# A change to a kernel

A Trainium2 kernel in Tile for eight cores. Each change is traced through the code before it is run; then its result is given, and at the end why.

## The inputs

From the reference program:

~~~python
kernel_name = 'mk_seq_postln_d1_jaxref_r4_e8e2b7'
~~~

The reference program's inputs, by name, type and shape, before any split over the cores:

~~~text
L0_attn_x: bfloat16 [8, 512, 256]
L0_attn_Wk: bfloat16 [256, 256]
L0_attn_Wq: bfloat16 [256, 256]
L0_attn_Wv: bfloat16 [256, 256]
L0_attn_Wo: bfloat16 [256, 256]
L0_attn_bo: bfloat16 [256]
L0_attn_kln_g: bfloat16 [16]
L0_attn_kln_b: bfloat16 [16]
L0_attn_qln_g: bfloat16 [16]
L0_attn_qln_b: bfloat16 [16]
L0_ffn_router_w: bfloat16 [8, 256]
L0_ffn_router_b: bfloat16 [8]
L0_ffn_temperature: bfloat16 [1]
L0_ffn_wg: bfloat16 [8, 256, 512]
L0_ffn_wp: bfloat16 [8, 256, 512]
L0_ffn_wo: bfloat16 [8, 512, 256]
~~~

## The kernel

This version passes the check below.

~~~python
import concourse.bass as bass
import concourse.tile as tile
from concourse import mybir
F32 = mybir.dt.float32
BF = mybir.dt.bfloat16
I32 = mybir.dt.int32
ALU = mybir.AluOpType
ACTF = mybir.ActivationFunctionType
AX = mybir.AxisListType
EPS = 1e-5
def input_shard_spec():
    return {"L0_attn_x": (("core_a", "core_b", "hbm"), None, None)}
def kernel(tc, ins, outs):
    nc = tc.nc
    out = outs[0]
    x_d = ins["L0_attn_x"]
    with (
        tc.sbuf_pool(name="const", bufs=1) as cp,
        tc.sbuf_pool(name="wts", bufs=1) as wp_,
        tc.sbuf_pool(name="act", bufs=1) as ap_,
        tc.sbuf_pool(name="work", bufs=3) as wk,
        tc.psum_pool(name="ps_s", bufs=2) as ps_s,
        tc.psum_pool(name="ps_a", bufs=1) as ps_a,
        tc.psum_pool(name="ps_m", bufs=1) as ps_m,
        tc.psum_pool(name="ps_o", bufs=2) as ps_o,
        tc.manual_schedule(engines={mybir.EngineType.PE, mybir.EngineType.DVE, mybir.EngineType.Activation, mybir.EngineType.Pool}),
    ):
        nc.scalar.preload_act_table_set("natural_log_exp_and_others")
        x_tok = ap_.tile([128, 4, 256], BF, name="x_tok")
        Wsb = {n: wp_.tile([128, 2, 256], BF, name=f"sb_{n}") for n in ("Wk", "Wq", "Wv", "Wo")}
        def load_w(eng, n):
            eng.dma_start(out=Wsb[n][:], in_=ins["L0_attn_" + n].rearrange("(b p) e -> p b e", p=128))
        p4 = cp.tile([16, 4], BF, name="p4")
        def load_p(eng, i):
            n = ("qln_g", "qln_b", "kln_g", "kln_b")[i]
            eng.dma_start(out=p4[:, i:i + 1], in_=ins["L0_attn_" + n].rearrange("(d o) -> d o", o=1))
        for hf in range(2):
            nc.sync.dma_start(out=x_tok[:, 2 * hf:2 * hf + 2], in_=x_d[0, 256 * hf:256 * hf + 256].rearrange("(b p) e -> p b e", p=128))
        load_w(nc.scalar, "Wk")
        load_w(nc.scalar, "Wq")
        load_p(nc.sync, 0)
        load_p(nc.sync, 1)
        load_p(nc.scalar, 2)
        load_p(nc.scalar, 3)
        load_w(nc.sync, "Wv")
        load_w(nc.sync, "Wo")
        rwb = cp.tile([8, 256], BF, name="rwb")
        nc.sync.dma_start(out=rwb[:], in_=ins["L0_ffn_router_w"][:, :])
        bo_b = cp.tile([128, 256], BF, name="bo_b")
        nc.sync.dma_start(out=bo_b[:], in_=ins["L0_attn_bo"][:].partition_broadcast(128))
        rb_b = cp.tile([128, 8], BF, name="rb_b")
        nc.sync.dma_start(out=rb_b[:], in_=ins["L0_ffn_router_b"][:].partition_broadcast(128))
        tmp_b = cp.tile([128, 1], BF, name="tmp_b")
        nc.sync.dma_start(out=tmp_b[:], in_=ins["L0_ffn_temperature"][:].partition_broadcast(128))
        wg = [wp_.tile([128, 2, 2, 512], BF, name=f"wg{h}") for h in range(4)]
        wpj = [wp_.tile([128, 2, 2, 512], BF, name=f"wpj{h}") for h in range(4)]
        wo = [wp_.tile([128, 2, 4, 256], BF, name=f"wo{h}") for h in range(4)]
        for h in range(4):
            e = slice(2 * h, 2 * h + 2)
            nc.sync.dma_start(out=wg[h][:], in_=ins["L0_ffn_wg"][e].rearrange("e (k p) f -> p e k f", p=128))
        for h in range(4):
            e = slice(2 * h, 2 * h + 2)
            nc.sync.dma_start(out=wpj[h][:], in_=ins["L0_ffn_wp"][e].rearrange("e (k p) f -> p e k f", p=128))
            nc.sync.dma_start(out=wo[h][:], in_=ins["L0_ffn_wo"][e].rearrange("e (k p) f -> p e k f", p=128))
        warm = cp.tile([128, 512], BF, name="warm")
        nc.vector.memset(warm[:], 0.0)
        ident = cp.tile([128, 128], BF, name="ident")
        nc.vector.memset(ident[:], 0.0)
        blk = cp.tile([128, 8, 16], BF, name="blk")
        nc.vector.memset(blk[:], 1.0 / 16)
        nc.gpsimd.affine_select(out=ident[:], in_=ident[:], compare_op=ALU.not_equal, fill=1.0, base=0, pattern=[[-1, 128]], channel_multiplier=1)
        nc.gpsimd.affine_select(out=blk[:], in_=blk[:], compare_op=ALU.is_ge, fill=0.0, base=0, pattern=[[-16, 8], [0, 16]], channel_multiplier=1)
        nc.gpsimd.affine_select(out=blk[:], in_=blk[:], compare_op=ALU.is_ge, fill=0.0, base=15, pattern=[[16, 8], [0, 16]], channel_multiplier=-1)
        blk2 = blk[:].rearrange("p a b -> p (a b)")
        epsc = cp.tile([128, 1], F32, name="epsc")
        nc.vector.memset(epsc[:], EPS)
        mhalf = cp.tile([128, 1], F32, name="mhalf")
        nc.vector.memset(mhalf[:], -0.5)
        va = ap_.tile([128, 4, 16, 17], BF, name="va")
        nc.vector.memset(va[:, :, :, 16:17], 1.0)
        onesf = cp.tile([128, 128], F32, name="onesf")
        nc.vector.memset(onesf[:], 1.0)
        e0 = cp.tile([128, 128], BF, name="e0")
        nc.vector.memset(e0[:], 0.0)
        nc.vector.memset(e0[0:1, :], 1.0)
        cen = cp.tile([128, 128], BF, name="cen")
        nc.vector.tensor_tensor(out=cen[:], in0=ident[:], in1=blk2, op=ALU.subtract)
        r16 = cp.tile([16, 8, 16], BF, name="r16")
        nc.vector.tensor_copy(r16[:], ident[0:16, 0:16].unsqueeze(1).to_broadcast([16, 8, 16]))
        identf = cp.tile([128, 128], F32, name="identf")
        nc.gpsimd.tensor_copy(identf[:], ident[:])
        aTs = ap_.tile([128, 2, 512], BF, name="aTs")
        nc.gpsimd.memset(aTs[:], 0.0)
        xT = ap_.tile([128, 2, 512], BF, name="xT")
        WT = {n: wp_.tile([128, 2, 256], BF, name=f"T_{n}") for n in Wsb}
        pwarm = ps_o.tile([128, 512], F32, name="pwarm", tag="o")
        for _ in range(5):
            nc.tensor.matmul(pwarm[:], lhsT=warm[:, 0:128], rhs=warm[:], start=True, stop=True, skip_group_check=True)
        def xT_part(k):
            pt = ps_a.tile([128, 512], BF, name="pt", tag="a")
            for b in range(4):
                nc.tensor.transpose(pt[:, b * 128:(b + 1) * 128], x_tok[:, b, k * 128:(k + 1) * 128], ident[:])
            (nc.scalar.copy if k else nc.vector.tensor_copy)(xT[:, k, :], pt[:])
        def wT_cen(n):
            pw = ps_m.tile([128, 512], F32, name="pw", tag="m")
            for k in range(2):
                for fb in range(2):
                    nc.tensor.matmul(pw[:, k * 256 + fb * 128:k * 256 + fb * 128 + 128], lhsT=Wsb[n][:, fb, k * 128:(k + 1) * 128], rhs=cen[:], start=True, stop=True, skip_group_check=True)
            return pw
        def wT_plain(n, cp_eng):
            pw = ps_m.tile([128, 512], BF, name="pwb", tag="m")
            for k in range(2):
                for fb in range(2):
                    nc.tensor.transpose(pw[:, k * 256 + fb * 128:k * 256 + fb * 128 + 128], Wsb[n][:, fb, k * 128:(k + 1) * 128], ident[:])
            cp_eng(WT[n][:].rearrange("p k f -> p (k f)"), pw[:])
        kT = [ap_.tile([128, 512], BF, name=f"kT{c}") for c in range(2)]
        qm = [ap_.tile([128, 4, 8, 128], BF, name=f"qm{c}") for c in range(2)]
        nt = {}
        def qk_mm(n, c, pq):
            for k in range(2):
                nc.tensor.matmul(pq, lhsT=WT[n][:, k, c * 128:(c + 1) * 128], rhs=xT[:, k, :], start=(k == 0), stop=(k == 1))
            sq = wk.tile([128, 512], BF, name="sq")
            nc.scalar.activation(sq[:], pq, ACTF.Square)
            nt[n, c] = [pq, sq]
        def qk_var(n, c, pv):
            nc.tensor.matmul(pv, lhsT=blk2, rhs=nt[n, c][1][:], start=True, stop=True)
            rs = wk.tile([128, 512], F32, name="rs")
            nc.scalar.activation(rs[:], pv, ACTF.Ln, bias=epsc[:])
            nc.scalar.activation(rs[:], rs[:], ACTF.Exp, scale=-0.5)
            nt[n, c].append(rs)
        def qk_mul(n, c):
            pq, _, rs = nt[n, c]
            qn = wk.tile([128, 512], BF, name="qn")
            nc.vector.tensor_tensor(out=qn[:], in0=pq, in1=rs[:], op=ALU.mult)
            nt[n, c].append(qn)
        def k_fin(c):
            nc.vector.tensor_scalar(out=kT[c][:], in0=nt["Wk", c][3][:], scalar1=gb[:, 2:3], scalar2=gb[:, 3:4], op0=ALU.mult, op1=ALU.add)
        def q_fin(c, heads, eng):
            qv = nt["Wq", c][3][:].rearrange("p (b i) -> p b i", b=4)
            for a in heads:
                eng.tensor_scalar(out=qm[c][:, :, a, :], in0=qv, scalar1=sc[:, a:a + 1], scalar2=bs[:, a:a + 1], op0=ALU.mult, op1=ALU.add)
        def v_part(h):
            pv = ps_s.tile([128, 2, 512], F32, name="pv", tag="s")
            for i in range(2):
                b = 2 * h + i
                for k in range(2):
                    nc.tensor.matmul(pv[:, i, 0:256], lhsT=xT[:, k, b * 128:(b + 1) * 128], rhs=WT["Wv"][:, k, :], start=(k == 0), stop=(k == 1))
            nc.scalar.copy(va[:, 2 * h:2 * h + 2, :, 0:16], pv[:, :, 0:256].rearrange("p b (h d) -> p b h d", d=16))
        gb = cp.tile([128, 4], F32, name="gb")
        sc = cp.tile([128, 8], F32, name="sc")
        bs = cp.tile([128, 8], F32, name="bs")
        pw = wT_cen("Wk")
        nc.vector.tensor_copy(WT["Wk"][:, 0, :], pw[:, 0:256])
        nc.scalar.copy(WT["Wk"][:, 1, :], pw[:, 256:512])
        xT_part(0)
        xT_part(1)
        pw = wT_cen("Wq")
        nc.vector.tensor_copy(WT["Wq"][:, 0, :], pw[:, 0:256])
        nc.scalar.copy(WT["Wq"][:, 1, :], pw[:, 256:512])
        pgb4 = ps_a.tile([128, 4], F32, name="pgb4", tag="a")
        nc.tensor.matmul(pgb4[:], lhsT=r16[:].rearrange("p a d -> p (a d)"), rhs=p4[:], start=True, stop=True)
        pk0 = ps_s.tile([128, 2, 512], F32, name="pk0", tag="s")
        pq0 = ps_s.tile([128, 2, 512], F32, name="pq0", tag="s")
        qk_mm("Wk", 0, pk0[:, 0])
        qk_mm("Wq", 0, pq0[:, 0])
        nc.vector.tensor_copy(gb[:], pgb4[:])
        nc.vector.tensor_scalar(out=sc[:], in0=blk[:, :, 0], scalar1=gb[:, 0:1], scalar2=None, op0=ALU.mult)
        nc.vector.tensor_scalar(out=bs[:], in0=blk[:, :, 0], scalar1=gb[:, 1:2], scalar2=None, op0=ALU.mult)
        qk_var("Wk", 0, pk0[:, 1])
        pk1 = ps_o.tile([128, 512], F32, name="pk1", tag="o")
        qk_mm("Wk", 1, pk1[:])
        qk_var("Wq", 0, pq0[:, 1])
        pq1 = ps_a.tile([128, 512], F32, name="pq1", tag="a")
        qk_mm("Wq", 1, pq1[:])
        wT_plain("Wv", nc.vector.tensor_copy)
        qk_mul("Wk", 0)
        k_fin(0)
        qk_mul("Wq", 0)
        q_fin(0, (2, 3, 7), nc.gpsimd)
        q_fin(0, (0, 1), nc.vector)
        pkv = ps_o.tile([128, 512], F32, name="pkv", tag="o")
        qk_var("Wk", 1, pkv[:])
        v_part(0)
        q_fin(0, (4, 5, 6), nc.vector)
        qk_mul("Wk", 1)
        pqv = ps_m.tile([128, 512], F32, name="pqv", tag="m")
        qk_var("Wq", 1, pqv[:])
        v_part(1)
        k_fin(1)
        qk_mul("Wq", 1)
        q_fin(1, (2, 3, 7), nc.gpsimd)
        q_fin(1, (0, 1, 4, 5, 6), nc.vector)
        wT_plain("Wo", nc.vector.tensor_copy)
        rwf = cp.tile([8, 256], F32, name="rwf")
        nc.gpsimd.tensor_copy(rwf[:], rwb[:])
        rwT = cp.tile([128, 2, 8], F32, name="rwT")
        itemp = cp.tile([128, 1], F32, name="itemp")
        nitemp = cp.tile([128, 1], F32, name="nitemp")
        rbt = cp.tile([128, 8], F32, name="rbt")
        srw = cp.tile([128, 8], F32, name="srw")
        def router_setup():
            prw = ps_a.tile([128, 2, 8], F32, name="prw", tag="a")
            for k in range(2):
                nc.tensor.transpose(prw[:, k, :], rwf[:, k * 128:(k + 1) * 128], identf[0:8, 0:8])
            nc.vector.tensor_copy(rwT[:], prw[:])
            psr = ps_a.tile([128, 8], F32, name="psr", tag="a")
            for k in range(2):
                nc.tensor.matmul(psr[:], lhsT=onesf[:], rhs=rwT[:, k, :], start=(k == 0), stop=(k == 1))
            nc.vector.tensor_copy(srw[:], psr[:])
            nc.vector.tensor_scalar(out=itemp[:], in0=tmp_b[:], scalar1=0.1, scalar2=None, op0=ALU.max)
            nc.vector.reciprocal(itemp[:], itemp[:])
            nc.vector.tensor_scalar(out=nitemp[:], in0=itemp[:], scalar1=-1.0, scalar2=None, op0=ALU.mult)
            nc.vector.tensor_scalar(out=rbt[:], in0=rb_b[:], scalar1=itemp[:], scalar2=None, op0=ALU.mult)
        x1 = ap_.tile([128, 4, 256], F32, name="x1")
        x1b = ap_.tile([128, 4, 256], BF, name="x1b")
        x1T = ap_.tile([128, 2, 512], BF, name="x1T")
        la = ap_.tile([128, 4, 8], F32, name="la")
        cm = ap_.tile([8, 4], F32, name="cm")
        IBS = (2, 0, 1, 3)
        banks = [(ib, cg, j) for ib in IBS for cg in range(4) for j in range(ib + 1)]
        units = [banks[i:i + 2] for i in range(0, len(banks), 2)]
        last_unit = {}
        for u, un in enumerate(units):
            for ib, cg, j in un:
                last_unit[ib, cg] = u
        Pt = {}
        def do_S(u):
            st = ps_s.tile([128, 2, 512], F32, name="st", tag="s")
            P = wk.tile([128, 2, 512], BF, name="P", tag="P", bufs=6)
            for i, (ib, cg, j) in enumerate(units[u]):
                c, hg = cg // 2, cg % 2
                nc.tensor.matmul(st[:, i, :], lhsT=kT[c][:, j * 128:(j + 1) * 128], rhs=qm[c][:, ib, 4 * hg:4 * hg + 4, :], start=True, stop=True)
            nc.scalar.activation(P[:], st[:], ACTF.Exp)
            for i, (ib, cg, j) in enumerate(units[u]):
                if j == ib:
                    pv = P[:, i, :].rearrange("p (h i) -> p h i", i=128)
                    nc.gpsimd.affine_select(out=pv, in_=pv, compare_op=ALU.is_ge, fill=0.0, base=0, pattern=[[0, 4], [1, 128]], channel_multiplier=-1)
                Pt[ib, cg, j] = P[:, i, :]
        po = {}
        def do_AV(ib, cg):
            if cg == 0:
                po[ib] = ps_o.tile([128, 16, 17], F32, name="po", tag="o")
            for a in range(4):
                h = 4 * cg + a
                for j in range(ib + 1):
                    nc.tensor.matmul(po[ib][:, h, :], lhsT=Pt[ib, cg, j][:, a * 128:(a + 1) * 128], rhs=va[:, j, h, :], start=(j == 0), stop=(j == ib), skip_group_check=True)
        ch = {}
        def ch0(ib):
            rc = wk.tile([128, 16], F32, name="rc")
            nc.vector.reciprocal(rc[:], po[ib][:, :, 16])
            at = wk.tile([128, 16, 16], BF, name="at")
            nc.vector.tensor_tensor(out=at[:], in0=po[ib][:, :, 0:16], in1=rc[:].unsqueeze(2).to_broadcast([128, 16, 16]), op=ALU.mult)
            ch[ib, "at"] = at
        def ch1(ib):
            cs = slice(ib * 128, ib * 128 + 128)
            py = ps_a.tile([128, 512], F32, name="py", tag="a")
            ch[ib, "py"] = py
            nc.tensor.matmul(py[:, 0:256], lhsT=ident[:], rhs=x_tok[:, ib, :], start=True, stop=False, skip_group_check=True)
            nc.tensor.matmul(py[:, 0:256], lhsT=ident[:], rhs=bo_b[:], start=False, stop=False, skip_group_check=True)
            for k in range(2):
                nc.tensor.matmul(py[:, 256 + k * 128:384 + k * 128], lhsT=ident[:], rhs=xT[:, k, cs], start=False, stop=False, skip_group_check=True)
                nc.tensor.matmul(py[:, 256 + k * 128:384 + k * 128], lhsT=bo_b[:, k * 128:(k + 1) * 128], rhs=e0[:], start=False, stop=False, skip_group_check=True)
            atv = ch[ib, "at"][:].rearrange("p h d -> p (h d)")
            pt = ps_m.tile([128, 2, 128], BF, name="ptt", tag="m")
            for k in range(2):
                nc.tensor.transpose(pt[:, k, :], atv[:, k * 128:(k + 1) * 128], ident[:])
            aT = wk.tile([128, 2, 128], BF, name="aT")
            nc.vector.tensor_tensor(out=aT[:], in0=pt[:], in1=aTs[:, :, cs], op=ALU.add)
            ch[ib, "aT"] = aT
        def ch2(ib):
            py, aT = ch[ib, "py"], ch[ib, "aT"]
            for k in range(2):
                for f in range(2):
                    nc.tensor.matmul(py[:, 256 + k * 128:384 + k * 128], lhsT=WT["Wo"][:, f, k * 128:(k + 1) * 128], rhs=aT[:, f, :], start=False, stop=(f == 1), skip_group_check=True)
            for f in range(2):
                nc.tensor.matmul(py[:, 0:256], lhsT=aT[:, f, :], rhs=WT["Wo"][:, f, :], start=False, stop=(f == 1), skip_group_check=True)
            yT = wk.tile([128, 2, 128], F32, name="yT", bufs=2)
            nc.scalar.copy(yT[:].rearrange("p k t -> p (k t)"), py[:, 256:512])
            ch[ib, "yT"] = yT
            st = wk.tile([128, 6], F32, name="bnst")
            nc.vector.bn_stats(out=st[:], in_=py[:, 0:256])
            mv = wk.tile([128, 2], F32, name="bnmv")
            nc.vector.bn_aggr(out=mv[:], in_=st[:])
            rs = wk.tile([128, 1], F32, name="bnrs")
            nc.vector.tensor_tensor(out=rs[:], in0=mv[:, 1:2], in1=epsc[:], op=ALU.add)
            nc.gpsimd.tensor_tensor(out=rs[:], in0=rs[:], in1=mhalf[:], op=ALU.pow)
            ch[ib, "mv"], ch[ib, "rs"] = mv, rs
        def ch3(ib):
            mv, rs, yT = ch[ib, "mv"], ch[ib, "rs"], ch[ib, "yT"]
            pr = ps_m.tile([128, 8], F32, name="pr", tag="m")
            for k in range(2):
                nc.tensor.matmul(pr[:], lhsT=yT[:, k, :], rhs=rwT[:, k, :], start=(k == 0), stop=(k == 1))
            nc.vector.tensor_scalar(out=x1[:, ib, :], in0=ch[ib, "py"][:, 0:256], scalar1=mv[:, 0:1], scalar2=rs[:], op0=ALU.subtract, op1=ALU.mult)
            nc.gpsimd.tensor_copy(x1b[:, ib, :], x1[:, ib, :])
            s0 = wk.tile([128, 8], F32, name="s0")
            nc.vector.scalar_tensor_tensor(out=s0[:], in0=srw[:], scalar=mv[:, 0:1], in1=pr[:], op0=ALU.mult, op1=ALU.subtract)
            nrs = wk.tile([128, 1], F32, name="nrs")
            nc.vector.tensor_tensor(out=nrs[:], in0=rs[:], in1=nitemp[:], op=ALU.mult)
            s1 = wk.tile([128, 8], F32, name="s1")
            nc.vector.scalar_tensor_tensor(out=s1[:], in0=s0[:], scalar=nrs[:], in1=rbt[:], op0=ALU.mult, op1=ALU.add)
            mx = wk.tile([128, 1], F32, name="mx")
            nc.vector.tensor_reduce(out=mx[:], in_=s1[:], axis=AX.X, op=ALU.max, negate=True)
            ch[ib, "s1"], ch[ib, "mx"] = s1, mx
        def ch4(ib):
            cs = slice(ib * 128, ib * 128 + 128)
            ex = wk.tile([128, 8], F32, name="ex")
            es = wk.tile([128, 1], F32, name="es")
            nc.scalar.activation(ex[:], ch[ib, "s1"][:], ACTF.Exp, bias=ch[ib, "mx"][:], accum_out=es[:])
            nc.scalar.activation(es[:], es[:], ACTF.Ln)
            ch[ib, "es"] = es
            pt = ps_a.tile([128, 2, 128], BF, name="px1", tag="a")
            for k in range(2):
                nc.tensor.transpose(pt[:, k, :], x1b[:, ib, k * 128:(k + 1) * 128], ident[:])
            nc.vector.tensor_copy(x1T[:, :, cs], pt[:])
        def ch5(ib):
            nc.vector.tensor_scalar(out=la[:, ib, :], in0=ch[ib, "s1"][:], scalar1=ch[ib, "mx"][:], scalar2=ch[ib, "es"][:], op0=ALU.add, op1=ALU.subtract)
        def ch6(ib):
            pl = ps_m.tile([8, 128], F32, name="pl", tag="m")
            nc.tensor.transpose(pl[:], la[:, ib, :], identf[:])
            nc.vector.tensor_reduce(out=cm[:, ib:ib + 1], in_=pl[:], axis=AX.X, op=ALU.max)
        rg = [ap_.tile([128, 8, 4, 128], BF, name=f"rg{b}") for b in range(4)]
        gq = []
        def g_mm(dst, b, e):
            for f in range(4):
                for k in range(2):
                    nc.tensor.matmul(dst[:, f * 128:(f + 1) * 128], lhsT=wg[e // 2][:, e % 2, k, f * 128:(f + 1) * 128], rhs=x1T[:, k, b * 128:b * 128 + 128], start=(k == 0), stop=(k == 1), skip_group_check=True)
        def g_one(b, e):
            pg = ps_m.tile([128, 512], F32, name="pg", tag="m")
            g_mm(pg, b, e)
            nc.vector.tensor_scalar(out=rg[b][:, e].rearrange("p f t -> p (f t)"), in0=pg[:], scalar1=0.0, scalar2=None, op0=ALU.max)
        def g_two(b, e):
            pg = ps_s.tile([128, 2, 512], F32, name="pg2", tag="s")
            g_mm(pg[:, 0], b, e)
            g_mm(pg[:, 1], b, e + 1)
            nc.scalar.activation(rg[b][:, e:e + 2].rearrange("p e f t -> p e (f t)"), pg[:], ACTF.Relu)
        def fill(n):
            for _ in range(n):
                if not gq:
                    return
                b, e = gq.pop(0)
                if late[0] and e % 2 == 0:
                    gq.pop(0)
                    g_two(b, e)
                else:
                    g_one(b, e)
        late = [False]
        A = wk.tile([128, 4, 8], F32, name="A")
        G = wk.tile([128, 4, 8], BF, name="G")
        def row_sum():
            r = wk.tile([128, 4], F32, name="rsum")
            nc.vector.tensor_reduce(out=r[:], in_=A[:], axis=AX.X, op=ALU.add)
            return r
        def row_scale(r):
            nc.vector.reciprocal(r[:], r[:])
            nc.vector.tensor_tensor(out=A[:], in0=A[:], in1=r[:].unsqueeze(2).to_broadcast([128, 4, 8]), op=ALU.mult)
        def sink0():
            cmx = wk.tile([8, 1], F32, name="cmx")
            nc.vector.tensor_reduce(out=cmx[:], in_=cm[:], axis=AX.X, op=ALU.max)
            cmb = wk.tile([8, 128], F32, name="cmb")
            nc.vector.tensor_copy(cmb[:], cmx[:].to_broadcast([8, 128]))
            pc = ps_a.tile([128, 8], F32, name="pc", tag="a")
            nc.tensor.matmul(pc[:], lhsT=cmb[:], rhs=identf[0:8, 0:8], start=True, stop=True)
            nc.vector.tensor_tensor(out=la[:], in0=la[:], in1=pc[:].unsqueeze(1).to_broadcast([128, 4, 8]), op=ALU.subtract)
            nc.scalar.activation(A[:], la[:], ACTF.Exp)
        def sink_it(it):
            if it > 0:
                row_scale(row_sum())
            pcs = ps_a.tile([128, 8], F32, name="pcs", tag="a")
            for b in range(4):
                nc.tensor.matmul(pcs[:], lhsT=onesf[:], rhs=A[:, b, :], start=(b == 0), stop=(b == 3))
            rcs = wk.tile([128, 8], F32, name="rcs")
            nc.vector.reciprocal(rcs[:], pcs[:])
            nc.vector.tensor_tensor(out=A[:], in0=A[:], in1=rcs[:].unsqueeze(1).to_broadcast([128, 4, 8]), op=ALU.mult)
        def sink_end():
            r = row_sum()
            nc.vector.tensor_scalar(out=r[:], in0=r[:], scalar1=1e-8, scalar2=None, op0=ALU.add)
            row_scale(r)
            v8 = wk.tile([128, 4, 8], F32, name="v8")
            rep = wk.tile([128, 4, 8], F32, name="rep")
            vs = wk.tile([128, 4], F32, name="vs")
            for b in range(4):
                nc.vector.max(out=v8[:, b, :], in_=A[:, b, :])
            nc.vector.tensor_tensor(out=vs[:], in0=v8[:, :, 0], in1=v8[:, :, 1], op=ALU.add)
            nc.vector.tensor_scalar(out=vs[:], in0=vs[:], scalar1=1e-8, scalar2=None, op0=ALU.add)
            nc.vector.reciprocal(vs[:], vs[:])
            nc.vector.memset(v8[:, :, 2:8], -7.0)
            for b in range(4):
                nc.vector.match_replace(out=rep[:, b, :], in_to_replace=v8[:, b, :], in_values=A[:, b, :], imm_value=-1.0)
            nc.vector.tensor_scalar(out=rep[:], in0=rep[:], scalar1=0.0, scalar2=None, op0=ALU.is_lt)
            nc.vector.tensor_tensor(out=A[:], in0=A[:], in1=rep[:], op=ALU.mult)
            nc.vector.tensor_tensor(out=G[:], in0=A[:], in1=vs[:].unsqueeze(2).to_broadcast([128, 4, 8]), op=ALU.mult)
        xg = ap_.tile([128, 8, 2, 512], BF, name="xg")
        def gate_x(e):
            pgb = ps_a.tile([128, 512], F32, name="pgb", tag="a")
            for b in range(4):
                nc.tensor.matmul(pgb[:, b * 128:(b + 1) * 128], lhsT=G[:, b, e:e + 1].to_broadcast([128, 128]), rhs=ident[:], start=True, stop=True, skip_group_check=True)
            gbs = wk.tile([128, 512], BF, name="gbs", bufs=2)
            nc.scalar.copy(gbs[:], pgb[:])
            nc.vector.tensor_tensor(out=xg[:, e], in0=x1T[:], in1=gbs[:].unsqueeze(1).to_broadcast([128, 2, 512]), op=ALU.mult)
        hs = {}
        def p_two(b, e):
            pp = ps_s.tile([128, 2, 512], F32, name="pp", tag="s")
            for i in range(2):
                for f in range(4):
                    for k in range(2):
                        nc.tensor.matmul(pp[:, i, f * 128:(f + 1) * 128], lhsT=wpj[e // 2][:, i, k, f * 128:(f + 1) * 128], rhs=xg[:, e + i, k, b * 128:b * 128 + 128], start=(k == 0), stop=(k == 1), skip_group_check=True)
            h = wk.tile([128, 2, 4, 128], BF, name="h")
            nc.vector.tensor_tensor(out=h[:].rearrange("p e f t -> p e (f t)"), in0=rg[b][:, e:e + 2].rearrange("p e f t -> p e (f t)"), in1=pp[:], op=ALU.mult)
            hs[b, e] = h
        acc = {}
        fin = [ap_.tile([128, 256], BF, name=f"fin{b}") for b in range(4)]
        every = [ap_.tile([128, 8, 256], BF, name=f"every{b}") for b in range(4)]
        def down_two(b, e):
            if e == 0:
                acc[b] = ps_o.tile([128, 256], F32, name="acc", tag="o")
            for i in range(2):
                for f in range(4):
                    nc.tensor.matmul(acc[b][:], lhsT=hs[b, e][:, i, f, :], rhs=wo[e // 2][:, i, f, :], start=(e + i == 0 and f == 0), stop=(e + i == 7 and f == 3), skip_group_check=True)
        with tc.collective(replica_groups=[list(range(8))], shared_outs=[t[:] for t in every], sems=4) as cc:
            def finish_block(b):
                y = wk.tile([128, 256], F32, name="y2")
                nc.vector.scalar_tensor_tensor(out=y[:], in0=x1[:, b, :], scalar=2.0, in1=acc[b][:], op0=ALU.mult, op1=ALU.add)
                layernorm(nc, wk, y, fin[b][:], epsc, mhalf)
                cc.remote_dma_broadcast_einops(every[b][:], fin[b][:], remote_sem=cc.sems[b], repeat="R p f -> S p R f")
                cc.wait_inc(cc.sems[b], 16, acquire=[every[b][:]])
                nc.sync.dma_start(out=out[:, b * 128:(b + 1) * 128, :].rearrange("r p e -> p r e"), in_=every[b][:])
            todo = {}
            def at_step(u, f, *a):
                todo.setdefault(u, []).append((f, a))
            n = len(units)
            start = -9
            for (ib, cg), u in last_unit.items():
                at_step(u + 2, do_AV, ib, cg)
                if cg == 3:
                    start = max(u + 2, start + 5)
                    for i, f in enumerate((ch0, ch1, ch2, None, ch3, ch4, ch5, ch6)):
                        if f:
                            at_step(start + i, f, ib)
                    at_step(start + 6, gq.extend, [(ib, e) for e in range(8)])
            at_step(2, router_setup)
            for u in range(start + 9):
                if u < n:
                    do_S(u)
                else:
                    late[0] = True
                for f, a in todo.get(u, ()):
                    f(*a)
                fill(1)
            sink0()
            fill(1)
            for it in range(3):
                sink_it(it)
                fill(1)
            sink_end()
            fill(len(gq) // 2 - 2)
            gate_x(0)
            fill(1)
            gate_x(1)
            fill(1)
            gate_x(2)
            gate_x(3)
            pend = None
            for b in range(4):
                for e in range(0, 8, 2):
                    p_two(b, e)
                    if b == 0 and e < 4:
                        gate_x(e + 4)
                        gate_x(e + 5)
                    if pend:
                        down_two(*pend)
                        if pend[1] == 6:
                            finish_block(pend[0])
                    pend = (b, e)
            down_two(*pend)
            finish_block(3)
def layernorm(nc, wk, y, dst, epsc, mhalf):
    st = wk.tile([128, 6], F32, name="bnst")
    nc.vector.bn_stats(out=st[:], in_=y[:])
    mv = wk.tile([128, 2], F32, name="bnmv")
    nc.vector.bn_aggr(out=mv[:], in_=st[:])
    rs = wk.tile([128, 1], F32, name="bnrs")
    nc.vector.tensor_tensor(out=rs[:], in0=mv[:, 1:2], in1=epsc[:], op=ALU.add)
    nc.gpsimd.tensor_tensor(out=rs[:], in0=rs[:], in1=mhalf[:], op=ALU.pow)
    nc.vector.tensor_scalar(out=dst, in0=y[:], scalar1=mv[:, 0:1], scalar2=rs[:], op0=ALU.subtract, op1=ALU.mult)
~~~

## The check

Each version is built for the chip and then run in the instruction-level simulator with its race detector on. The run must end, and the outputs must be finite and agree with the reference within bounds. A version can fail by a data race, a semaphore race, a deadlock, NaN or inf, wrong values, a read of memory that it has not written, or a refusal by the build. The simulator fills memory that was never written with NaN and refuses most reads of bytes that still belong to an earlier tile. Tile gives a tile its slot at its first write; tiles of one tag take their slots in the order in which the code first writes them, while other ready work may be reordered; a deadlock over slots is found when the kernel is built.

## Change 1, to the kernel above

~~~diff
--- before.py
+++ after.py
@@ -91,28 +91,33 @@
         nc.gpsimd.tensor_copy(identf[:], ident[:])
         aTs = ap_.tile([128, 2, 512], BF, name="aTs")
         nc.gpsimd.memset(aTs[:], 0.0)
+        half_bank = ps_m.tile([128, 2, 256], F32, name="half_bank")
+        halves = [0]
+        def half():
+            halves[0] += 1
+            return half_bank[:, halves[0] % 2]
         xT = ap_.tile([128, 2, 512], BF, name="xT")
         WT = {n: wp_.tile([128, 2, 256], BF, name=f"T_{n}") for n in Wsb}
         pwarm = ps_o.tile([128, 512], F32, name="pwarm", tag="o")
         for _ in range(5):
             nc.tensor.matmul(pwarm[:], lhsT=warm[:, 0:128], rhs=warm[:], start=True, stop=True, skip_group_check=True)
         def xT_part(k):
-            pt = ps_a.tile([128, 512], BF, name="pt", tag="a")
+            pt = ps_o.tile([128, 512], BF, name="pt", tag="o") if k else ps_a.tile([128, 512], BF, name="pt", tag="a")
             for b in range(4):
                 nc.tensor.transpose(pt[:, b * 128:(b + 1) * 128], x_tok[:, b, k * 128:(k + 1) * 128], ident[:])
             (nc.scalar.copy if k else nc.vector.tensor_copy)(xT[:, k, :], pt[:])
-        def wT_cen(n):
-            pw = ps_m.tile([128, 512], F32, name="pw", tag="m")
+        def wT_cen(n, pw):
             for k in range(2):
                 for fb in range(2):
                     nc.tensor.matmul(pw[:, k * 256 + fb * 128:k * 256 + fb * 128 + 128], lhsT=Wsb[n][:, fb, k * 128:(k + 1) * 128], rhs=cen[:], start=True, stop=True, skip_group_check=True)
-            return pw
+            nc.vector.tensor_copy(WT[n][:, 0, :], pw[:, 0:256])
+            nc.scalar.copy(WT[n][:, 1, :], pw[:, 256:512])
         def wT_plain(n, cp_eng):
-            pw = ps_m.tile([128, 512], BF, name="pwb", tag="m")
+            pw = half().bitcast(BF)
             for k in range(2):
                 for fb in range(2):
                     nc.tensor.transpose(pw[:, k * 256 + fb * 128:k * 256 + fb * 128 + 128], Wsb[n][:, fb, k * 128:(k + 1) * 128], ident[:])
-            cp_eng(WT[n][:].rearrange("p k f -> p (k f)"), pw[:])
+            cp_eng(WT[n][:].rearrange("p k f -> p (k f)"), pw)
         kT = [ap_.tile([128, 512], BF, name=f"kT{c}") for c in range(2)]
         qm = [ap_.tile([128, 4, 8, 128], BF, name=f"qm{c}") for c in range(2)]
         nt = {}
@@ -124,7 +129,7 @@
             nt[n, c] = [pq, sq]
         def qk_var(n, c, pv):
             nc.tensor.matmul(pv, lhsT=blk2, rhs=nt[n, c][1][:], start=True, stop=True)
-            rs = wk.tile([128, 512], F32, name="rs")
+            rs = wk.tile([128, 512], F32, name="rs", bufs=2)
             nc.scalar.activation(rs[:], pv, ACTF.Ln, bias=epsc[:])
             nc.scalar.activation(rs[:], rs[:], ACTF.Exp, scale=-0.5)
             nt[n, c].append(rs)
@@ -139,58 +144,58 @@
             qv = nt["Wq", c][3][:].rearrange("p (b i) -> p b i", b=4)
             for a in heads:
                 eng.tensor_scalar(out=qm[c][:, :, a, :], in0=qv, scalar1=sc[:, a:a + 1], scalar2=bs[:, a:a + 1], op0=ALU.mult, op1=ALU.add)
-        def v_part(h):
-            pv = ps_s.tile([128, 2, 512], F32, name="pv", tag="s")
+        def v_part(h, pv):
             for i in range(2):
                 b = 2 * h + i
                 for k in range(2):
-                    nc.tensor.matmul(pv[:, i, 0:256], lhsT=xT[:, k, b * 128:(b + 1) * 128], rhs=WT["Wv"][:, k, :], start=(k == 0), stop=(k == 1))
-            nc.scalar.copy(va[:, 2 * h:2 * h + 2, :, 0:16], pv[:, :, 0:256].rearrange("p b (h d) -> p b h d", d=16))
+                    nc.tensor.matmul(pv[:, i * 256:i * 256 + 256], lhsT=xT[:, k, b * 128:(b + 1) * 128], rhs=WT["Wv"][:, k, :], start=(k == 0), stop=(k == 1), skip_group_check=True)
+            nc.scalar.copy(va[:, 2 * h:2 * h + 2, :, 0:16], pv.rearrange("p (b h d) -> p b h d", b=2, d=16))
         gb = cp.tile([128, 4], F32, name="gb")
         sc = cp.tile([128, 8], F32, name="sc")
         bs = cp.tile([128, 8], F32, name="bs")
-        pw = wT_cen("Wk")
-        nc.vector.tensor_copy(WT["Wk"][:, 0, :], pw[:, 0:256])
-        nc.scalar.copy(WT["Wk"][:, 1, :], pw[:, 256:512])
+        wkq = ps_s.tile([128, 2, 512], F32, name="wkq", tag="s")
+        wT_cen("Wk", wkq[:, 0])
         xT_part(0)
         xT_part(1)
-        pw = wT_cen("Wq")
-        nc.vector.tensor_copy(WT["Wq"][:, 0, :], pw[:, 0:256])
-        nc.scalar.copy(WT["Wq"][:, 1, :], pw[:, 256:512])
-        pgb4 = ps_a.tile([128, 4], F32, name="pgb4", tag="a")
-        nc.tensor.matmul(pgb4[:], lhsT=r16[:].rearrange("p a d -> p (a d)"), rhs=p4[:], start=True, stop=True)
+        wT_cen("Wq", wkq[:, 1])
+        pq0 = ps_s.tile([128, 2, 512], F32, name="pq0", tag="s")
+        qk_mm("Wq", 0, pq0[:, 0])
         pk0 = ps_s.tile([128, 2, 512], F32, name="pk0", tag="s")
-        pq0 = ps_s.tile([128, 2, 512], F32, name="pq0", tag="s")
         qk_mm("Wk", 0, pk0[:, 0])
-        qk_mm("Wq", 0, pq0[:, 0])
-        nc.vector.tensor_copy(gb[:], pgb4[:])
+        pgb4 = half()[:, 0:4]
+        nc.tensor.matmul(pgb4, lhsT=r16[:].rearrange("p a d -> p (a d)"), rhs=p4[:], start=True, stop=True)
+        nc.vector.tensor_copy(gb[:], pgb4)
         nc.vector.tensor_scalar(out=sc[:], in0=blk[:, :, 0], scalar1=gb[:, 0:1], scalar2=None, op0=ALU.mult)
         nc.vector.tensor_scalar(out=bs[:], in0=blk[:, :, 0], scalar1=gb[:, 1:2], scalar2=None, op0=ALU.mult)
+        qk_var("Wq", 0, pq0[:, 1])
+        wT_plain("Wv", nc.vector.tensor_copy)
         qk_var("Wk", 0, pk0[:, 1])
+        pq1 = ps_o.tile([128, 512], F32, name="pq1", tag="o")
+        qk_mm("Wq", 1, pq1[:])
         pk1 = ps_o.tile([128, 512], F32, name="pk1", tag="o")
         qk_mm("Wk", 1, pk1[:])
-        qk_var("Wq", 0, pq0[:, 1])
-        pq1 = ps_a.tile([128, 512], F32, name="pq1", tag="a")
-        qk_mm("Wq", 1, pq1[:])
-        wT_plain("Wv", nc.vector.tensor_copy)
+        wT_plain("Wo", nc.vector.tensor_copy)
+        qk_mul("Wq", 0)
+        q_fin(0, (0, 1), nc.vector)
         qk_mul("Wk", 0)
         k_fin(0)
-        qk_mul("Wq", 0)
-        q_fin(0, (2, 3, 7), nc.gpsimd)
-        q_fin(0, (0, 1), nc.vector)
-        pkv = ps_o.tile([128, 512], F32, name="pkv", tag="o")
-        qk_var("Wk", 1, pkv[:])
-        v_part(0)
-        q_fin(0, (4, 5, 6), nc.vector)
+        q_fin(0, (2, 3), nc.vector)
+        qkv1 = ps_s.tile([128, 2, 512], F32, name="qkv1", tag="s")
+        qk_var("Wq", 1, qkv1[:, 0])
+        qk_var("Wk", 1, qkv1[:, 1])
+        q_fin(0, (4, 5), nc.gpsimd)
+        q_fin(0, (6, 7), nc.vector)
+        pvv = ps_a.tile([128, 512], F32, name="pvv", tag="a")
+        v_part(0, pvv[:])
+        qk_mul("Wq", 1)
+        q_fin(1, (0, 1), nc.vector)
         qk_mul("Wk", 1)
-        pqv = ps_m.tile([128, 512], F32, name="pqv", tag="m")
-        qk_var("Wq", 1, pqv[:])
-        v_part(1)
         k_fin(1)
-        qk_mul("Wq", 1)
-        q_fin(1, (2, 3, 7), nc.gpsimd)
-        q_fin(1, (0, 1, 4, 5, 6), nc.vector)
-        wT_plain("Wo", nc.vector.tensor_copy)
+        q_fin(1, (5, 6, 7), nc.gpsimd)
+        q_fin(1, (2, 3, 4), nc.vector)
+        def v_late():
+            pvv = ps_a.tile([128, 512], F32, name="pvv", tag="a")
+            v_part(1, pvv[:])
         rwf = cp.tile([8, 256], F32, name="rwf")
         nc.gpsimd.tensor_copy(rwf[:], rwb[:])
         rwT = cp.tile([128, 2, 8], F32, name="rwT")
@@ -236,14 +241,15 @@
                     pv = P[:, i, :].rearrange("p (h i) -> p h i", i=128)
                     nc.gpsimd.affine_select(out=pv, in_=pv, compare_op=ALU.is_ge, fill=0.0, base=0, pattern=[[0, 4], [1, 128]], channel_multiplier=-1)
                 Pt[ib, cg, j] = P[:, i, :]
-        po = {}
+        po, pob = {}, {}
         def do_AV(ib, cg):
             if cg == 0:
-                po[ib] = ps_o.tile([128, 16, 17], F32, name="po", tag="o")
+                pob[ib] = ps_o.tile([128, 512], F32, name="po", tag="o")
+                po[ib] = pob[ib][:, 0:272].rearrange("p (h d) -> p h d", d=17)
             for a in range(4):
                 h = 4 * cg + a
                 for j in range(ib + 1):
-                    nc.tensor.matmul(po[ib][:, h, :], lhsT=Pt[ib, cg, j][:, a * 128:(a + 1) * 128], rhs=va[:, j, h, :], start=(j == 0), stop=(j == ib), skip_group_check=True)
+                    nc.tensor.matmul(po[ib][:, h], lhsT=Pt[ib, cg, j][:, a * 128:(a + 1) * 128], rhs=va[:, j, h, :], start=(j == 0), stop=(j == ib), skip_group_check=True)
         ch = {}
         def ch0(ib):
             rc = wk.tile([128, 16], F32, name="rc")
@@ -261,11 +267,11 @@
                 nc.tensor.matmul(py[:, 256 + k * 128:384 + k * 128], lhsT=ident[:], rhs=xT[:, k, cs], start=False, stop=False, skip_group_check=True)
                 nc.tensor.matmul(py[:, 256 + k * 128:384 + k * 128], lhsT=bo_b[:, k * 128:(k + 1) * 128], rhs=e0[:], start=False, stop=False, skip_group_check=True)
             atv = ch[ib, "at"][:].rearrange("p h d -> p (h d)")
-            pt = ps_m.tile([128, 2, 128], BF, name="ptt", tag="m")
-            for k in range(2):
-                nc.tensor.transpose(pt[:, k, :], atv[:, k * 128:(k + 1) * 128], ident[:])
+            pt = pob[ib][:, 272:400].bitcast(BF).rearrange("p (k t) -> p k t", k=2)
+            for k in range(2):
+                nc.tensor.transpose(pt[:, k], atv[:, k * 128:(k + 1) * 128], ident[:])
             aT = wk.tile([128, 2, 128], BF, name="aT")
-            nc.vector.tensor_tensor(out=aT[:], in0=pt[:], in1=aTs[:, :, cs], op=ALU.add)
+            nc.vector.tensor_tensor(out=aT[:], in0=pt, in1=aTs[:, :, cs], op=ALU.add)
             ch[ib, "aT"] = aT
         def ch2(ib):
             py, aT = ch[ib, "py"], ch[ib, "aT"]
@@ -287,13 +293,13 @@
             ch[ib, "mv"], ch[ib, "rs"] = mv, rs
         def ch3(ib):
             mv, rs, yT = ch[ib, "mv"], ch[ib, "rs"], ch[ib, "yT"]
-            pr = ps_m.tile([128, 8], F32, name="pr", tag="m")
-            for k in range(2):
-                nc.tensor.matmul(pr[:], lhsT=yT[:, k, :], rhs=rwT[:, k, :], start=(k == 0), stop=(k == 1))
+            pr = ch[ib, "py"][:, 256:264]
+            for k in range(2):
+                nc.tensor.matmul(pr, lhsT=yT[:, k, :], rhs=rwT[:, k, :], start=(k == 0), stop=(k == 1), skip_group_check=True)
             nc.vector.tensor_scalar(out=x1[:, ib, :], in0=ch[ib, "py"][:, 0:256], scalar1=mv[:, 0:1], scalar2=rs[:], op0=ALU.subtract, op1=ALU.mult)
             nc.gpsimd.tensor_copy(x1b[:, ib, :], x1[:, ib, :])
             s0 = wk.tile([128, 8], F32, name="s0")
-            nc.vector.scalar_tensor_tensor(out=s0[:], in0=srw[:], scalar=mv[:, 0:1], in1=pr[:], op0=ALU.mult, op1=ALU.subtract)
+            nc.vector.scalar_tensor_tensor(out=s0[:], in0=srw[:], scalar=mv[:, 0:1], in1=pr, op0=ALU.mult, op1=ALU.subtract)
             nrs = wk.tile([128, 1], F32, name="nrs")
             nc.vector.tensor_tensor(out=nrs[:], in0=rs[:], in1=nitemp[:], op=ALU.mult)
             s1 = wk.tile([128, 8], F32, name="s1")
@@ -308,42 +314,43 @@
             nc.scalar.activation(ex[:], ch[ib, "s1"][:], ACTF.Exp, bias=ch[ib, "mx"][:], accum_out=es[:])
             nc.scalar.activation(es[:], es[:], ACTF.Ln)
             ch[ib, "es"] = es
-            pt = ps_a.tile([128, 2, 128], BF, name="px1", tag="a")
-            for k in range(2):
-                nc.tensor.transpose(pt[:, k, :], x1b[:, ib, k * 128:(k + 1) * 128], ident[:])
-            nc.vector.tensor_copy(x1T[:, :, cs], pt[:])
+            pt = ch[ib, "py"][:, 384:512].bitcast(BF).rearrange("p (k t) -> p k t", k=2)
+            for k in range(2):
+                nc.tensor.transpose(pt[:, k], x1b[:, ib, k * 128:(k + 1) * 128], ident[:])
+            nc.vector.tensor_copy(x1T[:, :, cs], pt)
         def ch5(ib):
             nc.vector.tensor_scalar(out=la[:, ib, :], in0=ch[ib, "s1"][:], scalar1=ch[ib, "mx"][:], scalar2=ch[ib, "es"][:], op0=ALU.add, op1=ALU.subtract)
         def ch6(ib):
-            pl = ps_m.tile([8, 128], F32, name="pl", tag="m")
-            nc.tensor.transpose(pl[:], la[:, ib, :], identf[:])
-            nc.vector.tensor_reduce(out=cm[:, ib:ib + 1], in_=pl[:], axis=AX.X, op=ALU.max)
+            pl = ch[ib, "py"][0:8, 256:384]
+            nc.tensor.transpose(pl, la[:, ib, :], identf[:])
+            nc.vector.tensor_reduce(out=cm[:, ib:ib + 1], in_=pl, axis=AX.X, op=ALU.max)
         rg = [ap_.tile([128, 8, 4, 128], BF, name=f"rg{b}") for b in range(4)]
         gq = []
-        def g_mm(dst, b, e):
-            for f in range(4):
+        def g_mm(dst, b, e, fs):
+            for i, f in enumerate(fs):
                 for k in range(2):
-                    nc.tensor.matmul(dst[:, f * 128:(f + 1) * 128], lhsT=wg[e // 2][:, e % 2, k, f * 128:(f + 1) * 128], rhs=x1T[:, k, b * 128:b * 128 + 128], start=(k == 0), stop=(k == 1), skip_group_check=True)
-        def g_one(b, e):
-            pg = ps_m.tile([128, 512], F32, name="pg", tag="m")
-            g_mm(pg, b, e)
-            nc.vector.tensor_scalar(out=rg[b][:, e].rearrange("p f t -> p (f t)"), in0=pg[:], scalar1=0.0, scalar2=None, op0=ALU.max)
-        def g_two(b, e):
-            pg = ps_s.tile([128, 2, 512], F32, name="pg2", tag="s")
-            g_mm(pg[:, 0], b, e)
-            g_mm(pg[:, 1], b, e + 1)
-            nc.scalar.activation(rg[b][:, e:e + 2].rearrange("p e f t -> p e (f t)"), pg[:], ACTF.Relu)
+                    nc.tensor.matmul(dst[:, i * 128:(i + 1) * 128], lhsT=wg[e // 2][:, e % 2, k, f * 128:(f + 1) * 128], rhs=x1T[:, k, b * 128:b * 128 + 128], start=(k == 0), stop=(k == 1), skip_group_check=True)
         def fill(n):
             for _ in range(n):
                 if not gq:
                     return
                 b, e = gq.pop(0)
-                if late[0] and e % 2 == 0:
-                    gq.pop(0)
-                    g_two(b, e)
-                else:
-                    g_one(b, e)
-        late = [False]
+                for h in range(2):
+                    pg = half()
+                    g_mm(pg, b, e, (2 * h, 2 * h + 1))
+                    nc.vector.tensor_scalar(out=rg[b][:, e, 2 * h:2 * h + 2, :].rearrange("p f t -> p (f t)"), in0=pg, scalar1=0.0, scalar2=None, op0=ALU.max)
+        late = []
+        def fill_late(n):
+            for _ in range(n):
+                if not gq:
+                    return
+                b, e = gq.pop(0)
+                if not late:
+                    pg = ps_s.tile([128, 2, 512], F32, name="pg2", tag="s")
+                    late.extend([pg[:, 0], pg[:, 1]])
+                dst = late.pop(0)
+                g_mm(dst, b, e, range(4))
+                nc.scalar.activation(rg[b][:, e].rearrange("p f t -> p (f t)"), dst, ACTF.Relu)
         A = wk.tile([128, 4, 8], F32, name="A")
         G = wk.tile([128, 4, 8], BF, name="G")
         def row_sum():
@@ -365,11 +372,11 @@
         def sink_it(it):
             if it > 0:
                 row_scale(row_sum())
-            pcs = ps_a.tile([128, 8], F32, name="pcs", tag="a")
-            for b in range(4):
-                nc.tensor.matmul(pcs[:], lhsT=onesf[:], rhs=A[:, b, :], start=(b == 0), stop=(b == 3))
+            pcs = ps_a.tile([128, 4, 8], F32, name="pcs", tag="a")
+            nc.tensor.matmul(pcs[:], lhsT=onesf[:], rhs=A[:], start=True, stop=True)
             rcs = wk.tile([128, 8], F32, name="rcs")
-            nc.vector.reciprocal(rcs[:], pcs[:])
+            nc.vector.tensor_reduce(out=rcs[:], in_=pcs[:].rearrange("p b e -> p e b"), axis=AX.X, op=ALU.add)
+            nc.vector.reciprocal(rcs[:], rcs[:])
             nc.vector.tensor_tensor(out=A[:], in0=A[:], in1=rcs[:].unsqueeze(1).to_broadcast([128, 4, 8]), op=ALU.mult)
         def sink_end():
             r = row_sum()
@@ -391,7 +398,7 @@
             nc.vector.tensor_tensor(out=G[:], in0=A[:], in1=vs[:].unsqueeze(2).to_broadcast([128, 4, 8]), op=ALU.mult)
         xg = ap_.tile([128, 8, 2, 512], BF, name="xg")
         def gate_x(e):
-            pgb = ps_a.tile([128, 512], F32, name="pgb", tag="a")
+            pgb = ps_o.tile([128, 512], F32, name="pgb", tag="o")
             for b in range(4):
                 nc.tensor.matmul(pgb[:, b * 128:(b + 1) * 128], lhsT=G[:, b, e:e + 1].to_broadcast([128, 128]), rhs=ident[:], start=True, stop=True, skip_group_check=True)
             gbs = wk.tile([128, 512], BF, name="gbs", bufs=2)
@@ -412,14 +419,14 @@
         every = [ap_.tile([128, 8, 256], BF, name=f"every{b}") for b in range(4)]
         def down_two(b, e):
             if e == 0:
-                acc[b] = ps_o.tile([128, 256], F32, name="acc", tag="o")
+                acc[b] = half()
             for i in range(2):
                 for f in range(4):
-                    nc.tensor.matmul(acc[b][:], lhsT=hs[b, e][:, i, f, :], rhs=wo[e // 2][:, i, f, :], start=(e + i == 0 and f == 0), stop=(e + i == 7 and f == 3), skip_group_check=True)
+                    nc.tensor.matmul(acc[b], lhsT=hs[b, e][:, i, f, :], rhs=wo[e // 2][:, i, f, :], start=(e + i == 0 and f == 0), stop=(e + i == 7 and f == 3), skip_group_check=True)
         with tc.collective(replica_groups=[list(range(8))], shared_outs=[t[:] for t in every], sems=4) as cc:
             def finish_block(b):
                 y = wk.tile([128, 256], F32, name="y2")
-                nc.vector.scalar_tensor_tensor(out=y[:], in0=x1[:, b, :], scalar=2.0, in1=acc[b][:], op0=ALU.mult, op1=ALU.add)
+                nc.vector.scalar_tensor_tensor(out=y[:], in0=x1[:, b, :], scalar=2.0, in1=acc[b], op0=ALU.mult, op1=ALU.add)
                 layernorm(nc, wk, y, fin[b][:], epsc, mhalf)
                 cc.remote_dma_broadcast_einops(every[b][:], fin[b][:], remote_sem=cc.sems[b], repeat="R p f -> S p R f")
                 cc.wait_inc(cc.sems[b], 16, acquire=[every[b][:]])
@@ -437,26 +444,27 @@
                         if f:
                             at_step(start + i, f, ib)
                     at_step(start + 6, gq.extend, [(ib, e) for e in range(8)])
-            at_step(2, router_setup)
+            at_step(1, v_late)
+            at_step(3, router_setup)
             for u in range(start + 9):
                 if u < n:
                     do_S(u)
-                else:
-                    late[0] = True
+                    if gq:
+                        fill(1)
                 for f, a in todo.get(u, ()):
                     f(*a)
-                fill(1)
+                    if u >= n and f not in (ch0, ch5):
+                        fill_late(1)
             sink0()
-            fill(1)
+            fill_late(1)
             for it in range(3):
                 sink_it(it)
-                fill(1)
+                fill_late(3)
             sink_end()
-            fill(len(gq) // 2 - 2)
+            fill_late(max(0, len(gq) - 3))
             gate_x(0)
-            fill(1)
             gate_x(1)
-            fill(1)
+            fill_late(3)
             gate_x(2)
             gate_x(3)
             pend = None
~~~

### Trace

1. The diff, in order.
- `half_bank`, one F32 [128, 2, 256] tile in `ps_m`; `half()` hands out its two 1 KiB halves in turn. `xT_part(1)` moves to `ps_o` tag "o".
- `wT_cen` takes its PSUM view as an argument and does its copies; `wT_plain` uses a half viewed as BF.
- `rs` in `qk_var` gets `bufs=2`.
- `v_part` takes a 512-column view. The q/k setup is reordered with q first; new tiles `wkq` and `qkv1` (tag "s"), `pvv` (tag "a").
- `po` becomes columns 0:272 of a full-bank tile `pob`; `ptt` moves to its columns 272:400.
- `pr`, `px1` and `pl` move into columns 256:264, 384:512 and 256:384 of `py` (tag "a").
- `g_mm`, `fill` and the new `fill_late` replace `g_one` and `g_two`.
- `pcs` becomes one matmul plus a reduction; `pgb` moves to tag "o"; `acc` becomes a half.
- The step loop: `v_late` at step 1, `router_setup` at step 3, new fills.

2. PSUM space. `ps_s` holds 2 slots of 4 KiB, which is 4 banks; `ps_o` 2 banks; `ps_a` 1; `ps_m` 1, since every tag "m" use is replaced by `half_bank`. The total is 8 banks of 8. It fits.

3. Setup slots of tag "s". The order is `wkq`, `pq0`, `pk0`, `qkv1`, with 2 slots. `pk0` needs `wkq` free; its readers are the copies in both `wT_cen` calls, coded earlier. `qkv1` needs `pq0` free; its last reader is `qk_mul("Wq", 0)`, which is coded before `qk_var("Wq", 1, qkv1[:, 0])`. No cycle here.

4. Setup slots elsewhere. Tag "o" runs `pwarm`, `pt`, `pq1`, `pk1`; the third needs `pwarm`, which ended with the warm matmuls, and the fourth needs `pt`, read by `nc.scalar.copy` earlier. The `rs` tile with 2 slots is allotted for Wq0, Wk0, Wq1, Wk1; `qk_mul` of Wq0 and Wk0 come before the third. `qn` with 3 slots: the fourth is for Wk1, and all `q_fin(0, ...)` calls precede it. These close.

5. The halves. Does a `start=True` in one half spoil an open group in the other? The Trainium skill's PSUM page states that such a matmul clears the bits of the whole 2 KiB bank but not the data. In `down_two`, block b ends with e=6 before b+1 begins with e=0, so no two `acc` groups are open at once. In `g_mm` each 128-column group is closed by k=1 before the next opens. A DVE read of one half beside a PE write of the other falls in one tile and one bank, where Tile orders the pair. Closed.

6. Trip table for the step loop. `IBS = (2, 0, 1, 3)` gives 12, 4, 8 and 16 banks, 40 in all, hence n = 20 units. The last units per `cg` are:
- ib 2: 1, 2, 4, 5
- ib 0: 6, 6, 7, 7
- ib 1: 8, 9, 10, 11
- ib 3: 13, 15, 17, 19

`start = max(u + 2, start + 5)` from -9 then gives:
- ib 2: max(7, -4) = 7
- ib 0: max(9, 12) = 12
- ib 1: max(13, 17) = 17
- ib 3: max(21, 22) = 22

The tuple `(ch0, ch1, ch2, None, ch3, ch4, ch5, ch6)` puts `ch1` at start+1, `ch3` at start+4, `ch4` at start+5 and `ch6` at start+7.

7. `pob` lifetimes, 2 slots of tag "o". ib 2 runs from step 3 to its `ch1` at step 8. ib 0 starts at step 8 in the other slot and ends at 13. ib 1 starts at 10, after 8. ib 3 starts at 15, after 13. `ptt` occupies columns 272:400, apart from `po`, and `ch0` reads `po` before. Closed.

8. V timing. The first `do_AV(2, 0)` is at step 3 and reads `va` blocks 0 to 2; `v_late` writes blocks 2 and 3 at step 1. `router_setup` at 3 precedes `ch3(2)` at 11. Both finish with tag "a" before `ch1(2)` at 8. Closed.

9. `py` lifetime. Tag "a" belongs to `ps_a` with `bufs=1`, and the diff leaves that line alone. Formerly `py` was last read in `ch3` at start+4, and `pl` lived in `ps_m`. Now `pl = ch[ib, "py"][0:8, 256:384]` is written and read in `ch6`, at start+7. For ib 2, `py` is first written at step 8 and last touched at step 14.

10. Does another tag "a" tile come in between? `ch1(0)` is at 12+1 = 13 and does `py = ps_a.tile([128, 512], F32, name="py", tag="a")` followed at once by `nc.tensor.matmul(py[:, 0:256], lhsT=ident[:], ...)`. That first write needs the only slot, and the slot is released only after every accessor of the old `py`, including the transpose into `pl` and its `tensor_reduce` at step 14.

11. Could PE run the step-14 transpose first? The kernel opens `tc.manual_schedule(engines={mybir.EngineType.PE, mybir.EngineType.DVE, ...})`, which names both PE and DVE, so their work stands in the written order. On PE the ident matmul of `ch1(0)` at step 13 is ahead of `nc.tensor.transpose(pl, la[:, ib, :], identf[:])` at 14. The matmul waits for a slot whose release waits for that transpose. This is a cycle. If reordering were allowed on PE the transpose could move up, since it needs only `ch5(2)`; the named engines speak against that.

12. It repeats: `ch1(1)` at 18 against `ch6(0)` at 19, and `ch1(3)` at 23 against `ch6(1)` at 24. The two lifetimes overlap by one step each time.

13. `px1` and `pr` within `py`. `yT` has read columns 256:512 before `pr` overwrites 256:264, and `x1` reads columns 0:256, which no later write touches. The values would be right.

14. `fill_late`. The `late` list holds the second half of `pg2`; no other tag "s" tile is written while u ≥ n until `p_two`, since `do_S` stops. `fill_late(max(0, len(gq) - 3))` and then `fill_late(3)` drain `gq`, so all of `rg` is written before `p_two`. Closed.

15. `pcs`. `rhs=A[:]` has 32 columns, and the sum over b moves into `tensor_reduce` over the rearranged view. The result equals the four accumulated matmuls. Closed.

16. Weighing: the only fault found is the slot cycle of tag "a" between steps 13 and 14. It depends on fixed numbers and not on timing, and it is met when slots are given during the build. The forecast is a deadlock over the single `ps_a` slot, first at `ch1(0)` waiting on `ch6(2)`.

Verdict before the run: it deadlocks (chance of passing: 8 in 100).

### Result

The version deadlocked.

~~~text
concourse.bass_interp.DeadlockException: Deadlock detected!
Tile py_602 (needed by I-603, InstMatmult from kernel.py::264) is waiting for a slot of tag 'a' of pool 'ps_a' (bufs=1); all of that tag's slots are held by py_481.
If the tiles on a line above must be live at the same time, raise bufs= for their tag or give some of them another tag.
Core 0, ins I-604, InstMatmult from kernel.py::265 deadlocked waiting for instruction I-603, InstMatmult from kernel.py::264 to start in instruction I-604
Core 0, ins I-605, InstMatmult from kernel.py::267 deadlocked waiting for instruction I-604, InstMatmult from kernel.py::265 to start in instruction I-605
Core 0, ins I-606, InstMatmult from kernel.py::268 deadlocked waiting for instruction I-605, InstMatmult from kernel.py::267 to start in instruction I-606
Core 0, ins I-606, InstMatmult from kernel.py::268 deadlocked waiting for instruction I-604, InstMatmult from kernel.py::265 to start in instruction I-606
Core 0, ins I-607, InstMatmult from kernel.py::267 deadlocked waiting for instruction I-604, InstMatmult from kernel.py::265 to start in instruction I-607
Core 0, ins I-607, InstMatmult from kernel.py::267 deadlocked waiting for instruction I-606, InstMatmult from kernel.py::268 to start in instruction I-607
Core 0, ins I-608, InstMatmult from kernel.py::268 deadlocked waiting for instruction I-604, InstMatmult from kernel.py::265 to start in instruction I-608
Core 0, ins I-608, InstMatmult from kernel.py::268 deadlocked waiting for instruction I-606, InstMatmult from kernel.py::268 to start in instruction I-608
Core 0, ins I-608, InstMatmult from kernel.py::268 deadlocked waiting for instruction I-607, InstMatmult from kernel.py::267 to start in instruction I-608
Core 0, ins I-609, InstMatmult from kernel.py::272 deadlocked waiting for instruction I-608, InstMatmult from kernels/tile_own_2
~~~

## Trying a fix

Steps 10 and 11 found this: py_602, needed by I-603 at line 264, is the py of ch1(0). It waits for the one 'a' slot of ps_a, held by py_481, the py of ch1(2), whose last use is pl in ch6(2).

~~~diff
--- before.py
+++ after.py
@@ -322,5 +322,5 @@
             nc.vector.tensor_scalar(out=la[:, ib, :], in0=ch[ib, "s1"][:], scalar1=ch[ib, "mx"][:], scalar2=ch[ib, "es"][:], op0=ALU.add, op1=ALU.subtract)
         def ch6(ib):
-            pl = ch[ib, "py"][0:8, 256:384]
+            pl = half()[0:8, 0:128]
             nc.tensor.transpose(pl, la[:, ib, :], identf[:])
             nc.vector.tensor_reduce(out=cm[:, ib:ib + 1], in_=pl, axis=AX.X, op=ALU.max)
~~~

Now py ends in ch4 at start+5, before the next ch1 at start+6 or later; the pairs are 12 and 13, 17 and 18, 22 and 23. PSUM stays at 8 banks. The transpose into half_bank meets only closed groups of fill, and acc begins after ch6(3). Same-bank use is ordered by Tile in written order. The remaining risk is a second fault behind the deadlock, in the rearranged setup or in the views that mix F32 and BF; none was found. Chance of passing: 85 in 100.

The patched version passed the check.

The pass confirms that a `py` ending in `ch4` frees the slot in time; it was not run on a chip. The patch cures the fault for the check. It gives up one part of the change, `pl` inside `py`; `pl` now takes its turn in `half_bank`, ordered against the fills there. Raising `start + 5` to `start + 6` would also do by the code, since `ch6` is then listed before `ch1` in their shared step; no run tested it.

## Why change 1 failed

`ps_a` has `bufs=1`, so only one `py` can hold the slot, and the next first write waits for every access of the old tile. That rule comes from the code and the message. In an order kept by `manual_schedule`, no access of the old tile may therefore stand on PE behind the first matmul of the next `ch1`, or wait for work that does. The kernel before the change last read `py` in `ch3`, at start+4, and kept `pl` in `ps_m`.

On a chip. The build stops while the instructions are being ordered, so no program exists and nothing reaches a chip.

The trace in hindsight. One clause is false: step 2 says that every tag "m" use is replaced by `half_bank`, but `pw` of `wT_cen` went to `wkq`, `pqv` to `qkv1`, `ptt` to `pob`, and `pr` and `pl` to `py`. No tag "m" tile is left, so the count of 8 banks stands.

Steps 9 to 11 decided it. The recount of step 6 agrees: 20 units, starts 7, 12, 17 and 22. Step 11 rested on a reading of `manual_schedule` for PE order; the message supports it, as I-609, the transpose at line 272 into `pob`, waits for I-608, a matmul into `py`, with no tile shared between their outputs.

The repeats in step 12 were not seen in a run, because the build stopped at the first cycle. The deadlock left steps 13 to 15 open. The patched version keeps `pr` and `px1` in `py`, and the changed `pcs` and `fill_late`, and it passed, which supports their conclusions.

To carry over. When scratch results are moved into a tile of a tag with N slots, recompute the step of its last access and see that, at the first write of each later tile of that tag in the fixed engine order, fewer than N tiles of the tag are still live. Here N is 1. Within one step the order of the list decides.
